# A change to a kernel

A Trainium2 kernel in Tile. Each change is traced through the code before it is run; then its result is given, and at the end why.

## The inputs

From the reference program:

~~~python
kernel_name = 'mk_conv_preact_d2_conv_nchw96_fb47f2'
~~~

The reference program's inputs, by name, type and shape:

~~~text
x: float32 [8, 96, 128, 128]
L0_conv_W_is: float32 [384, 96, 1, 3]
L0_conv_b_is: float32 [384]
L0_conv_W_ss: float32 [384, 96, 3]
L0_conv_b_ss: float32 [384]
L1_conv_dec_filters: float32 [384, 1, 6, 6]
L1_conv_rec_w: float32 [96, 4, 6, 6]
L1_conv_ln_w: float32 [96]
L1_conv_ln_b: float32 [96]
L1_conv_se_w1: float32 [18, 288]
L1_conv_se_b1: float32 [18]
L1_conv_se_w2: float32 [288, 18]
L1_conv_se_b2: float32 [288]
L1_conv_in_proj_w: float32 [384, 96]
L1_conv_conv_w: float32 [192, 1, 3, 3]
L1_conv_conv_b: float32 [192]
L1_conv_x_proj_w: float32 [4, 38, 192]
L1_conv_dt_w: float32 [4, 192, 6]
L1_conv_dt_b: float32 [4, 192]
L1_conv_A_logs: float32 [768, 16]
L1_conv_Ds: float32 [768]
L1_conv_out_norm_w: float32 [192]
L1_conv_out_norm_b: float32 [192]
L1_conv_out_proj_w: float32 [96, 192]
~~~

## The kernel

This version passes the check below. Parts that the changes do not touch are left out, as marked.

~~~python
from contextlib import ExitStack
import concourse.bass as bass
import concourse.tile as tile
from concourse import mybir
from concourse._compat import with_exitstack
F32 = mybir.dt.float32
AF = mybir.ActivationFunctionType
ALU = mybir.AluOpType
AX = mybir.AxisListType
PSUM = bass.MemoryType.PSUM
DRAM = bass.MemoryType.DRAM
B, C, H, W = 8, 96, 128, 128
H2, W2 = H // 2, W // 2
L = H2 * W2
DI = 192
NS = 16
NG = 3
# ... lines 18 to 28 stand in the diff
    mv = small.tile([C, B, 2], F32, name=f"mv_{tag}")
    for b in range(B):
# ... lines 31 to 44 left out
    nc.scalar.activation(std, gv_ps, AF.Sqrt, bias=eps[:C])
# ... lines 46 to 48 left out
def forward_kernel(ctx: ExitStack, tc: tile.TileContext, i, out):
# ... lines 50 to 57 left out
    u_d = per_image("u_d", [2, DI, L])
    sz_d = per_image("sz_d", [DI, L])
    bc_d = per_image("bc_d", [4, 2 * NS, L])
    dt_d = per_image("dt_d", [128, L])
    yf_d = per_image("yf_d", [128, 3, L])
    y_d = per_image("y_d", [2, DI, L])
# ... lines 64 to 69 left out
    with ExitStack() as s:
        wp = s.enter_context(tc.tile_pool(name="l0w", bufs=1))
        blk = s.enter_context(tc.tile_pool(name="l0blk", bufs=2))
# ... lines 73 to 81 left out
        def place(lanes, chunk, src):
            for m in range(3):
                nc.sync.dma_start(wq[lanes, chunk, m, 0:96], src[:, m, :])
                nc.sync.dma_start(wq[lanes, chunk, m, 96:128], src[:, 3, 32 * m:32 * m + 32])
# ... lines 86 to 105 left out
            xb = blk.tile([128, B, RB * W], F32, name="xb")
# ... lines 107 to 111 left out
        with tc.tile_pool(name="gn0ps", bufs=2, space=PSUM) as ps:
# ... lines 113 to 125 left out
        ps = s.enter_context(tc.tile_pool(name="l0ps", bufs=2, space=PSUM))
        for k in range(NBLK):
            rows = slice(k * RB, (k + 1) * RB)
            xb = blk.tile([128, B, RB * W], F32, name="xb")
# ... lines 130 to 183 left out
        with tc.tile_pool(name="gn1ps", bufs=2, space=PSUM) as pn:
# ... lines 185 to 193 left out
    with ExitStack() as s:
        wp = s.enter_context(tc.tile_pool(name="bw", bufs=1))
# ... lines 196 to 206 left out
        with tc.tile_pool(name="setup", bufs=1) as su, tc.tile_pool(name="setps", bufs=1, space=PSUM) as sps:
# ... lines 208 to 214 left out
            wl = su.tile([128, 2, NG, 3, 3, 4], F32, name="wl")
# ... lines 216 to 241 left out
            wl = su.tile([128, 2, NG, 3, 3, 4], F32, name="wl2")
# ... lines 243 to 263 left out
            w0 = su.tile([C, 2 * DI], F32, name="w0")
# ... lines 265 to 276 left out
            nc.sync.dma_start(cwb, i["conv_w"].unsqueeze(0).to_broadcast([C + 1, 9, DI]))
            nc.vector.tensor_tensor(wc[:, :, 0:DI], cwb, w1n[:, 0:DI].unsqueeze(1).to_broadcast([C + 1, 9, DI]), ALU.mult)
            cb = su.tile([C + 1, DI], F32, name="cb")
            nc.sync.dma_start(cb[C:C + 1, :], i["conv_b"].rearrange("d o -> o d"))
# ... lines 281 to 290 stand in the diff
        xw = wp.tile([128, 2, 2, 128], F32, name="xw")
        nc.vector.memset(xw, 0.0)
        for odr in range(2):
            bc0, dt0 = (0, 64) if odr == 0 else (64, 0)
            for kk in range(2):
                k = odr + 2 * kk
                for part_i, (d0, m) in enumerate(((0, 128), (128, 64))):
# ... lines 298 to 304 left out
        ident = wp.tile([128, 128], F32, name="ident")
        nc.sync.dma_start(ident, i["ident"])
        dtrow = [64, 0, 96, 32]
        dw = wp.tile([128, 2, 3, 128], F32, name="dw")
# ... lines 309 to 313 left out
        av = wp.tile([128, 2, 3, NS], F32, name="av")
        for k in range(4):
            r, p, h0 = dtrow[k], k // 2, k % 2
            nc.sync.dma_start(onecol[r + 6:r + 7, h0:h0 + 1], one)
            for q in range(3):
                ds = slice(64 * ((q + h0) % 3), 64 * ((q + h0) % 3) + 64)
                hs = slice(64 * h0, 64 * h0 + 64)
# ... lines 321 to 326 stand in the diff
        on = wp.tile([128, 128], F32, name="on")
        nc.vector.memset(on, 1.0 / DI)
        ceny = wp.tile([128, 2, DI], F32, name="ceny")
        nc.vector.memset(ceny, 0.0)
        for part_i, (d0, m) in enumerate(parts):
            nc.sync.dma_start(ceny[0:m, part_i, d0:d0 + m], i["ident"][0:m, 0:m])
        nc.vector.tensor_scalar_add(ceny, ceny, -1.0 / DI)
        dsk = wp.tile([128, 2, 4], F32, name="dsk")
        dsum = wp.tile([128, 2], F32, name="dsum")
        onw = wp.tile([128, 2, 2], F32, name="onw")
        wo = wp.tile([128, 2, C], F32, name="wo")
        wow = wp.tile([128, 2, 2, C], F32, name="wow")
        for part_i, (d0, m) in enumerate(parts):
# ... lines 340 to 362 left out
        nc.vector.tensor_scalar_mul(b2n, b2n, -1.0)
        xps = [wp.tile([C + 1, 18, W2 + 2], F32, name=f"xp{t}") for t in range(2)]
# ... lines 365 to 373 stand in the diff
        pinned = {}
        seen = [len(tc.nc.cur_bb.bb.instructions)]
        def pin():
            traced = tc.nc.cur_bb.bb.instructions
            for ins in traced[seen[0]:]:
                prev = pinned.get(ins.engine)
                if prev is not None:
                    tc.add_manual_dep(ins, prev.name, mybir.DependencyInfo(
                        mybir.DependencyClass.NoSync, mybir.DependencyReason.DATA), reason="order of the slots")
                pinned[ins.engine] = ins
            seen[0] = len(traced)
        class Job:
            def __init__(self, due, gen, after=(), take=(), give=(), urgent=0):
                self.due, self.rank, self.gen, self.after = due, due - urgent, gen, list(after)
                self.take, self.give = take, give
                self.started, self.done, self.at = False, False, 0
            def advance(self, now):
                self.at = now
                self.next = next(self.gen, None)
                if self.next is None:
# ... lines 394 to 400 stand in the diff
            return all(free[r] >= names.count(r) for r in names)
        def write(left, engines, full):
            moved = True
            while moved:
                moved = False
                for job in list(jobs):
                    if job.due > now[0] or not all(a.done and a.at < now[0] for a in job.after):
                        continue
                    if not job.started:
                        if not takes(job.take):
                            continue
                        for r in job.take:
                            free[r] -= 1
                        job.started = True
                        job.advance(now[0] - 99)
                        job.at = now[0] - 99
                    while not job.done:
                        eng, us, wait, take, give = job.next
                        if eng not in engines or now[0] < job.at + wait or not takes(take):
# ... lines 420 to 423 left out
                        for r in take:
                            free[r] -= 1
                        held = give
                        job.advance(now[0])
                        for r in held:
                            free[r] += 1
                        moved = True
                    if job.done:
                        jobs.remove(job)
        def add(due, gen, after=(), take=(), give=(), urgent=0):
            job = Job(due, gen, after, take, give, urgent)
            jobs.append(job)
            jobs.sort(key=lambda j: j.rank)
            return job
        EARLY, LATE = ("SP", "PE", "ACT"), ("DVE", "POOL")
        BANK, SHORT, NONE = ("bank",), ("short",), ()
        def hasten(job):
            if not job.done:
                job.due, job.rank = min(job.due, now[0]), -1e9
                for a in job.after:
                    hasten(a)
        def drain(until):
            for job in until:
                hasten(job)
            jobs.sort(key=lambda j: j.rank)
            while not all(j.done for j in until):
                big = dict(SP=1e9, PE=1e9, ACT=1e9, DVE=1e9, POOL=1e9)
                write(dict(big), EARLY, big)
                write(dict(big), LATE, big)
                now[0] += 1
                pin()
        def analysis(b, begin, end):
            part = io.tile([96, GW, H2 // 16], F32, name="part")
            llss, us, made, was = {}, {}, {}, {}
            NJ = H2 // 16
            def due(j, o=0.0):
                return begin + (end - begin) * (j + o) / (NJ + 1)
            def bands(j, g):
                yield "SP", 0, 0, NONE, NONE
                if g % 3 == 0:
                    llss[j, g // 3] = short("lls")
# ... lines 465 to 471 stand in the diff
                for px in range(2):
                    yield "ACT", 1.15, (3 if px == 0 else 0), (("ph",) if px == 0 else NONE), (("raw",) if px else NONE)
                    if px == 0:
                        ph = io.tile([128, 9, W2 + 2], F32, name="ph")
                    p = slice(64 * px, 64 * px + 64)
                    nc.scalar.activation(ph[p, :, 1:W2 + 1], raw[p, :, px::2], AF.Identity,
                                         scale=scr[p, g, b:b + 1], bias=bir[p, g, b:b + 1])
# ... lines 479 to 493 left out
            def norm(j, oy):
                yield "PE", 1.72, 1, BANK, NONE
                pm = ps.tile([C, 512], F32, name="pm", tag="mm")
                for hf in range(2):
                    nc.tensor.matmul(pm, cen[:, hf, oy, :], llss[j, hf][0:C], start=(hf == 0), stop=(hf == 1))
                yield "ACT", 0.6, 1, NONE, NONE
                sq = short("sq")
                nc.scalar.activation(sq[0:C], pm, AF.Square)
                yield "DVE", 0.68, 0, NONE, BANK
                xc = short("xc")
                nc.vector.tensor_copy(xc[0:C], pm)
                yield "PE", 0.86, 1, BANK, NONE
                pv = ps.tile([C, 512], F32, name="pv", tag="mm")
                nc.tensor.matmul(pv, om, sq[0:C], start=True, stop=True)
                yield "ACT", 1.25, 1, NONE, NONE
                nc.scalar.activation(pv, pv, AF.Ln, bias=eps[:C])
                nc.scalar.activation(pv, pv, AF.Exp, scale=-0.5)
                yield "DVE", 0.8, 0, NONE, BANK
                xp, other = xps[j % 2], xps[(j + 1) % 2]
                x3, v3 = (t.rearrange("p (r w) -> p r w", w=W2) for t in (xc[0:C], pv))
                nc.vector.tensor_mul(xp[0:C, 1 + oy:17 + oy:2, 1:W2 + 1], x3, v3)
                r, k, inside = (0, 0, j > 0) if oy == 0 else (17, 7, j < NJ - 1)
                nc.gpsimd.memset(xp[C:C + 1, r, 1:W2 + 1], 1.0 if inside else 0.0)
                if inside:
                    nc.vector.tensor_mul(other[0:C, 17 - r, 1:W2 + 1], x3[:, k], v3[:, k])
                else:
                    nc.gpsimd.memset(xp[0:C, r, :], 0.0)
# ... lines 521 to 529 left out
            def project(j, part_i):
                d0, m = parts[part_i]
                xp, r = xps[j // 2 % 2], j % 2 * 8
                pc = None
                for t0 in range(0, 9, 3):
                    yield "PE", 2.6, (1 if t0 == 0 else 0), (BANK if t0 == 0 else NONE), NONE
                    if t0 == 0:
                        pc = ps.tile([128, 8, W2], F32, name="pc", tag="mm")
                    for tap in range(t0, t0 + 3):
                        ty, tx = divmod(tap, 3)
                        nc.tensor.matmul(pc, wc[:, tap, d0:d0 + 128], xp[:, r + ty:r + ty + 8, tx:tx + W2],
                                         start=(tap == 0), stop=(tap == 8))
# ... lines 542 to 548 stand in the diff
                if part_i == 1:
                    yield "SP", 0, 0, NONE, NONE
                    nc.sync.dma_start(sz_d[b][128:192, 512 * j:512 * j + 512], u[64:128])
            def gate(j):
                yield "PE", 0.86, 1, BANK, NONE
                pz = ps.tile([128, 8, W2], F32, name="pz", tag="mm")
# ... lines 555 to 559 left out
            def x_proj(odr, rhs, at):
                bp, dp = (slice(0, 64), slice(64, 128)) if odr == 0 else (slice(64, 128), slice(0, 64))
                yield "PE", 1.72, 1, BANK, NONE
                px = ps.tile([128, 512], F32, name="px", tag="mm")
                for part_i, (d0, m) in enumerate(parts):
                    nc.tensor.matmul(px, xw[0:m, odr, part_i, :], rhs[part_i], start=(part_i == 0), stop=(part_i == 1))
                yield "ACT", 0.68, 1, NONE, BANK
                bcs = short("bcs")
                nc.scalar.activation(bcs, px, AF.Identity, bias=onecol[:, odr:odr + 1])
                yield "ACT", 1.0, 0, NONE, NONE
# ... lines 570 to 590 stand in the diff
                nc.vector.tensor_reduce(pooled, part, AX.X, ALU.add)
                yield "PE", 0.9, 1, BANK, NONE
                p1 = ps.tile([18, 1], F32, name="p1", tag="mm")
                for g in range(GW):
                    nc.tensor.matmul(p1, w1[:, g, :], pooled[:, g:g + 1], start=(g == 0), stop=(g == GW - 1))
                yield "ACT", 0.25, 1, NONE, BANK
                hs = io.tile([18, 1], F32, name="hs")
                nc.scalar.activation(hs, p1, AF.Relu, bias=b1)
                for g in range(GW):
# ... lines 600 to 603 left out
                    at = attn[:, g, b:b + 1]
                    nc.scalar.activation(at, p2, AF.Exp, scale=-1.0, bias=b2n[:, g:g + 1])
                    nc.scalar.activation(at, at, AF.Ln, bias=1.0)
                    nc.scalar.activation(at, at, AF.Exp, scale=-1.0)
            def put(at, gen, **more):
                return add(at, gen, urgent=60, **more)
            ends, last_bands = [], []
            normed, rows, old = {}, {}, []
# ... lines 612 to 618 stand in the diff
                gt = put(at(0.2), gate(j), after=normed[j // 2], take=SHORT * 2, give=SHORT * 2)
# ... lines 620 to 630 stand in the diff
                bd = []
                for g in range(GW):
                    bd.append(put(due(j, 0.16 * g), bands(j, g), after=[bd[g - g % 3]] if g % 3 else [],
                                  take=SHORT * (1 if g % 3 else 2) + ("raw", "wa"), give=SHORT))
                last_bands.extend(bd)
                before = [t for k in (2 * j - 4, 2 * j - 3) for t in rows.get(k, ())]
                n0 = put(due(j + 1), norm(j, 0), after=[*bd, *before, *(normed[j - 1] if j else [])],
                         take=SHORT * 2, give=SHORT * 2)
                n1 = put(due(j + 1, 0.05), norm(j, 1), after=[*bd, *before, n0] , take=SHORT * 2, give=SHORT * 4)
                normed[j] = [n0, n1]
                if j > 0:
                    conv(2 * j - 1)
                conv(2 * j)
            conv(2 * NJ - 1)
            return ends, put(due(NJ), attention(), after=last_bands)
        def synthesis(b, begin, end, after):
# ... lines 647 to 654 left out
            def block(g, j):
                cs = slice(16 * g, 16 * g + 16)
                yield "SP", 0, 0, NONE, NONE
                ph = (io.tile([128, 9, W2 + 2], F32, name="ph").rearrange("p r w -> p (r w)")
# ... lines 659 to 662 left out
                if j == H2 // 16 - 1:
                    nc.gpsimd.memset(ph[:, 8, :], 0.0)
                for oy in range(2):
                    m0, m1 = max(8 * j - 1 + oy, 0), min(8 * j + 8 + oy, H2 // 2)
                    t = m0 - (8 * j - 1 + oy)
                    p = 64 * oy
# ... lines 669 to 675 stand in the diff
                pd = None
                for k, ty in enumerate((0, 1)):
                    yield "PE", 2.6, (3 if k == 0 else 0), (BANK if k == 0 else NONE), NONE
                    if k == 0:
                        pd = ps.tile([128, 8, W2], F32, name="pd", tag="mm")
# ... lines 681 to 693 left out
            done, wt = [], {}
            for g in range(GW):
                at = lambda j: begin + (end - begin) * (nb * g + j) / (nb * GW)
                wt[g] = add(at(-2), weights(g), after=[*after, *(done[-2 * nb:-nb] if g > 1 else [])])
                for j in range(nb):
                    done.append(add(at(j), block(g, j), after=[*after, wt[g]], take=("raw", "ph"), give=("raw",)))
            return done
# ... lines 701 to 752 stand in the diff
                yield "SP", 0, 1, NONE, NONE
                nc.sync.dma_start(ll_d[b][:, o], lo[0:C])
# ... lines 755 to 799 stand in the diff
                                      bc_d[b][2 * p + h0, 2 * n0:2 * n0 + 2 * GN, c * CH:c * CH + CH].unsqueeze(0)
# ... lines 801 to 839 stand in the diff
        def y_out(b, c, q, y):
            yield "PE", 0.7, 1, BANK, NONE
            pt = ps.tile([128, CH], F32, name="pt", tag="mm")
            for t in range(CH // 128):
                nc.tensor.matmul(pt[:, 128 * t:128 * t + 128], y[:, 128 * t:128 * t + 128], ident,
                                 is_transpose=True, skip_group_check=True, start=(t == 0),
                                 stop=(t == CH // 128 - 1))
            yield "ACT", 0.92, 1, NONE, NONE
            nc.scalar.copy(y[0:64], pt[0:64])
# ... lines 849 to 965 stand in the diff
    import numpy as np
    a = {k: np.asarray(v) for k, v in inp.items()}
# ... lines 968 to 1018 left out
~~~

## The check

Each version is built for the chip and then run in the instruction-level simulator with its race detector on. The run must end, and the outputs must be finite and agree with the reference within bounds. A version can fail by a data race, a semaphore race, a deadlock, NaN or inf, wrong values, a read of memory that it has not written, or a refusal by the build. The simulator fills memory that was never written with NaN and refuses most reads of bytes that still belong to an earlier tile. Tile gives a tile its slot at its first write; tiles of one tag take their slots in the order in which the code first writes them, while other ready work may be reordered; a deadlock over slots is found when the kernel is built. The race detector takes semaphore waits and drains, with what follows from them, as order. Queue order serves between TensorE's matmuls and transposes, except in the row-tile case below; on another engine it does not order a compute instruction's write after an earlier compute instruction's read, whatever the distance. It also counts as data races, when nothing orders them, two engines on one PSUM bank and 32-partition quadrant, reads included; two matmuls from different row tiles of one tiling mode into one bank and quadrant; and two Pool instructions in which different Q7 cores both read or both write the same 16 partitions, the cores being counted from each operand's start partition. A wait on an engine's compute instruction covers its earlier compute instructions. Most reads of SBUF or PSUM bytes last written under another tensor's name are refused, padding included.

## Change 1, to the kernel above

~~~diff
--- before.py
+++ after.py
@@ -18,11 +18,11 @@
 RB = 4
 NBLK = H // RB
 GW = 6
-HALF = 32
+TURN = 16
 CH = 512
 NCHK = L // CH
 GN = 2
-NSHORT = 12
+NSHORT = 10
 GN_EPS = 1e-5
 LN_EPS = 1e-5
 def group_norm_affine(nc, small, psum, gmat, eps, stats, scale, bias, tag):
@@ -281,10 +281,10 @@
             nc.vector.tensor_add(wc[C:C + 1, 4, 0:DI], wc[C:C + 1, 4, 0:DI], cb[C:C + 1, :])
         sg = s.enter_context(tc.tile_pool(name="bsg", bufs=NSHORT))
         io = s.enter_context(tc.tile_pool(name="bio", bufs=2))
-        bcp = s.enter_context(tc.tile_pool(name="bbc", bufs=3))
+        bcp = s.enter_context(tc.tile_pool(name="bbc", bufs=6))
         sp = s.enter_context(tc.tile_pool(name="bs", bufs=2))
-        psh = s.enter_context(tc.tile_pool(name="bpsh", bufs=3, space=PSUM))
-        psy = s.enter_context(tc.tile_pool(name="bpsy", bufs=1, space=PSUM))
+        psh = s.enter_context(tc.tile_pool(name="bpsh", bufs=2, space=PSUM))
+        psy = s.enter_context(tc.tile_pool(name="bpsy", bufs=2, space=PSUM))
         ps = s.enter_context(tc.tile_pool(name="bps", bufs=2, space=PSUM))
         def short(name):
             return sg.tile([128, 512], F32, name=name, tag="short")
@@ -321,6 +321,7 @@
                 nc.sync.dma_start(dw[r:r + 6, p, q, hs], i["dt_wT"][k, :, ds])
                 nc.sync.dma_start(dw[r + 6:r + 7, p, q, hs], i["dt_b"][k, ds, :].rearrange("d o -> o d"))
                 nc.sync.dma_start(av[hs, p, q, :], i["A_logs"][k, ds, :])
+        nc.vector.tensor_scalar_max(av, av, -60.0)
         nc.scalar.activation(av, av, AF.Exp)
         nc.vector.tensor_scalar_mul(av, av, -1.0)
         parts = ((0, 128), (128, 64))
@@ -365,9 +366,9 @@
         for t in xps:
             nc.vector.memset(t, 0.0)
             nc.vector.memset(t[C:C + 1, :, 1:W2 + 1], 1.0)
-        turn_u = wp.tile([128, W2, HALF], F32, name="turn_u")
-        turn_y = wp.tile([128, H2, HALF], F32, name="turn_y")
-        turn_r = wp.tile([128, H2, HALF], F32, name="turn_r")
+        turn_u = wp.tile([128, W2, TURN], F32, name="turn_u")
+        turn_y = wp.tile([128, H2, TURN], F32, name="turn_y")
+        turn_r = wp.tile([128, H2, TURN], F32, name="turn_r")
         tc.no_sync_barrier()
         nc.scalar.preload_act_table_set("natural_log_exp_and_others")
         tc.no_sync_barrier()
@@ -394,7 +395,7 @@
                     self.done = True
                     for r in self.give:
                         free[r] += 1
-        free = dict(bank=2, short=NSHORT, raw=3, ph=2, wa=2)
+        free = dict(bank=2, short=NSHORT, raw=2, ph=2, wa=2)
         jobs = []
         now = [0]
         def takes(names):
@@ -465,7 +466,7 @@
                 lls = llss[j, g // 3]
                 wa = io.tile([128, 6, 128], F32, name="wa")
                 nc.sync.dma_start(wa.rearrange("p t c -> p (t c)"), wa_d[:, 6 * 128 * g:6 * 128 * g + 6 * 128])
-                raw = io.tile([128, 9, W], F32, name="raw", bufs=3)
+                raw = io.tile([128, 9, W], F32, name="raw")
                 for px in range(2):
                     nc.sync.dma_start(raw[64 * px:64 * px + 64],
                                       x1_d[b, g, :, :, 8 * j:8 * j + 9, :].rearrange("q c t w -> (q c) t w"))
@@ -542,7 +543,7 @@
                 yield from silu(pc.rearrange("p r w -> p (r w)"), f"u{j}{part_i}")
                 u = made[f"u{j}{part_i}"]
                 yield "ACT", 1.45, 1, NONE, NONE
-                hl = 8 * j % HALF
+                hl = 8 * j % TURN
                 turn = (turn_u if part_i == 0 else turn_r)[0:m, :, hl:hl + 8]
                 nc.scalar.copy(turn.rearrange("p w h -> p h w"), u[0:m].rearrange("p (h w) -> p h w", w=W2))
                 nc.scalar.dma_start(u_d[b][0, d0:d0 + m, 512 * j:512 * j + 512], u[0:m])
@@ -570,21 +571,22 @@
                 for dst, src in ((bc_d[b][odr], bcs[bp.start:bp.start + 32]),
                                  (bc_d[b][odr + 2], bcs[bp.start + 32:bp.start + 64]),
                                  (dt_d[b][dp], bcs[dp])):
-                    nc.scalar.dma_start(at(dst), src if odr == 0 else src.rearrange("p (w h) -> p w h", h=HALF))
+                    nc.scalar.dma_start(at(dst), src if odr == 0 else src.rearrange("p (w h) -> p w h", h=TURN))
             def rows_done(j):
                 yield from x_proj(0, [made.pop(f"u{j}0"), made.pop(f"u{j}1")[0:64]],
                                   lambda d: d[:, 512 * j:512 * j + 512])
-            def columns(half, c):
-                nw = 512 // HALF
+            def columns(part, c):
+                nw = 512 // TURN
                 yield from x_proj(
                     1, [turn_u[:, nw * c:nw * c + nw, :].rearrange("p w h -> p (w h)"),
                         turn_r[0:64, nw * c:nw * c + nw, :].rearrange("p w h -> p (w h)")],
-                    lambda d: d.rearrange("r (w h) -> r w h", h=H2)[:, nw * c:nw * c + nw, HALF * half:HALF * half + HALF])
-            def turned(half):
+                    lambda d: d.rearrange("r (w h) -> r w h", h=H2)[:, nw * c:nw * c + nw, TURN * part:TURN * part + TURN])
+            def turned(part):
                 yield "ACT", 0.68, 1, NONE, NONE
-                dst = u_d[b][1].rearrange("d (w h) -> d w h", h=H2)[:, :, HALF * half:HALF * half + HALF]
+                dst = u_d[b][1].rearrange("d (w h) -> d w h", h=H2)[:, :, TURN * part:TURN * part + TURN]
                 nc.scalar.dma_start(dst[0:128], turn_u)
                 nc.scalar.dma_start(dst[128:192], turn_r[0:64])
+                yield "SP", 0, 8, NONE, NONE
             def attention():
                 yield "DVE", 0.15, 1, NONE, NONE
                 pooled = io.tile([96, GW], F32, name="pooled")
@@ -612,7 +614,7 @@
             def conv(j):
                 nonlocal old
                 at = lambda o: due(j // 2 + 1, 0.5 * (j % 2) + 0.5 * o + 0.25)
-                first = list(old) if j % 4 == 0 else []
+                first = list(old) if j % 2 == 0 else []
                 seen = [*normed[j // 2], *(normed[j // 2 + 1] if j % 2 and j // 2 + 1 < NJ else [])]
                 pr = [put(at(0.3 * q), project(j, q), after=[*seen, *first], take=SHORT * 2, give=SHORT)
                       for q in range(2)]
@@ -620,11 +622,11 @@
                 rd = put(at(0.6), rows_done(j), after=pr, take=SHORT, give=SHORT * 3)
                 rows[j] = [*pr, gt]
                 ends.extend([*pr, gt, rd])
-                if j % 4 == 3:
-                    group = [p for t in range(j - 3, j + 1) for p in rows[t]]
-                    td = put(at(0.65), turned(j // 4), after=group)
-                    cl = [put(at(0.7 + 0.1 * c), columns(j // 4, c), after=group, take=SHORT, give=SHORT)
-                          for c in range(4)]
+                if j % 2:
+                    group = [*rows[j - 1], *rows[j]]
+                    td = put(at(0.62), turned(j // 2), after=group)
+                    cl = [put(at(0.65 + 0.1 * c), columns(j // 2, c), after=group, take=SHORT, give=SHORT)
+                          for c in range(2)]
                     old = [td, *cl]
                     ends.extend(old)
             for j in range(NJ):
@@ -669,7 +671,7 @@
                     nc.sync.dma_start(ph[p:p + 48, t:t + m1 - m0].rearrange("p r w -> p (r w)"),
                                       hi_d[b][g, 48 - 48 * oy:96 - 48 * oy, m0 * W2:m1 * W2])
                     nc.sync.dma_start(ph[p + 48:p + 64, t:t + m1 - m0], llv[:, m0:m1, 1 - oy, :])
-                xr = io.tile([128, 9, W], F32, name="raw", bufs=3)[0:64, 0:8]
+                xr = io.tile([128, 9, W], F32, name="raw")[0:64, 0:8]
                 for k in range(2):
                     nc.sync.dma_start(xr[32 * k:32 * k + 32], x1_d[b, g, 2 - 2 * k:4 - 2 * k, :, 8 * j + k:8 * j + k + 8, :]
                                       .rearrange("q c t w -> (q c) t w"))
@@ -701,52 +703,53 @@
         def output(b, begin, end, after):
             def block(j):
                 o = slice(512 * j, 512 * j + 512)
-                yz, sq, zt, uo = [], [], [], []
-                yield "SP", 0, 0, NONE, NONE
+                ys, zs = [], []
+                t, u = None, None
                 for part_i, (d0, m) in enumerate(parts):
-                    yr, yk, u, z = short("yr"), short("yk"), short("uo"), short("zo")
-                    nc.sync.dma_start(yr[0:m], y_d[b][0, d0:d0 + m, o])
-                    nc.sync.dma_start(yk[0:m], y_d[b][1, d0:d0 + m, o])
+                    yield "SP", 0, (1 if part_i else 0), NONE, NONE
+                    if part_i == 0:
+                        t, u = short("t"), short("uo")
+                    y, z = short("ysum"), short("zo")
+                    nc.sync.dma_start(y[0:m], y_d[b][0, d0:d0 + m, o])
+                    nc.sync.dma_start(t[0:m], y_d[b][1, d0:d0 + m, o])
                     nc.sync.dma_start(u[0:m], u_d[b][0, d0:d0 + m, o])
                     nc.sync.dma_start(z[0:m], sz_d[b][d0:d0 + m, o])
-                    yz.append(yr), sq.append(yk), zt.append(z), uo.append(u)
-                for part_i, (d0, m) in enumerate(parts):
-                    yield "POOL", 1.3, (3 if part_i == 0 else 0), NONE, NONE
-                    nc.gpsimd.tensor_add(yz[part_i][0:m], yz[part_i][0:m], sq[part_i][0:m])
-                for part_i, (d0, m) in enumerate(parts):
+                    ys.append(y), zs.append(z)
+                    yield "POOL", 1.3, 3, NONE, NONE
+                    nc.gpsimd.tensor_add(y[0:m], y[0:m], t[0:m])
                     yield "DVE", 1.0, 1, NONE, NONE
-                    u, yr = uo[part_i], yz[part_i]
-                    nc.vector.scalar_tensor_tensor(yr[0:m], u[0:m], dsum[0:m, part_i:part_i + 1], yr[0:m],
+                    nc.vector.scalar_tensor_tensor(y[0:m], u[0:m], dsum[0:m, part_i:part_i + 1], y[0:m],
                                                    ALU.mult, ALU.add)
+                sq, g = (t, ys[1]), (u, ys[0])
                 for part_i, (d0, m) in enumerate(parts):
                     yield "PE", 1.72, 1, BANK, NONE
                     pf = ps.tile([m, 512], F32, name="pf", tag="mm")
                     for k_i, (_, k) in enumerate(parts):
-                        nc.tensor.matmul(pf, ceny[0:k, k_i, d0:d0 + m], yz[k_i][0:k],
+                        nc.tensor.matmul(pf, ceny[0:k, k_i, d0:d0 + m], ys[k_i][0:k],
                                          start=(k_i == 0), stop=(k_i == 1))
                     yield "ACT", 0.6, 1, NONE, NONE
                     nc.scalar.activation(sq[part_i][0:m], pf, AF.Square)
                     yield "DVE", 0.68, 0, NONE, BANK
-                    nc.vector.tensor_mul(uo[part_i][0:m], pf, zt[part_i][0:m])
-                yield "PE", 1.72, 1, BANK, SHORT * 2
+                    nc.vector.tensor_mul(g[part_i][0:m], pf, zs[part_i][0:m])
+                yield "PE", 1.72, 1, BANK, NONE
                 pv = ps.tile([C, 512], F32, name="pv", tag="mm")
                 for part_i, (d0, m) in enumerate(parts):
                     nc.tensor.matmul(pv, on[0:m, 0:C], sq[part_i][0:m], start=(part_i == 0), stop=(part_i == 1))
                 yield "ACT", 1.3, 1, NONE, BANK
-                rs, lo = yz
+                rs, lo = sq
                 nc.scalar.activation(rs[0:C], pv, AF.Ln, bias=eps[:C])
                 nc.scalar.activation(rs[0:C], rs[0:C], AF.Exp, scale=-0.5)
                 yield "PE", 1.72, 0, BANK, NONE
                 po = ps.tile([C, 512], F32, name="po", tag="mm")
                 for part_i, (d0, m) in enumerate(parts):
-                    nc.tensor.matmul(po, wow[0:m, part_i, 0, :], uo[part_i][0:m],
+                    nc.tensor.matmul(po, wow[0:m, part_i, 0, :], g[part_i][0:m],
                                      start=(part_i == 0), stop=(part_i == 1))
                 yield "DVE", 0.68, 1, NONE, BANK
                 nc.vector.tensor_mul(lo[0:C], po, rs[0:C])
                 yield "PE", 1.72, 1, BANK, NONE
                 pq = ps.tile([C, 512], F32, name="pq", tag="mm")
                 for part_i, (d0, m) in enumerate(parts):
-                    nc.tensor.matmul(pq, wow[0:m, part_i, 1, :], zt[part_i][0:m],
+                    nc.tensor.matmul(pq, wow[0:m, part_i, 1, :], zs[part_i][0:m],
                                      start=(part_i == 0), stop=(part_i == 1))
                 yield "DVE", 0.68, 1, NONE, BANK
                 nc.vector.tensor_add(lo[0:C], pq, lo[0:C])
@@ -755,45 +758,74 @@
             done = []
             for j in range(L // 512):
                 done.append(add(begin + (end - begin) * j / (L // 512), block(j), after=[*after, *done[-1:]],
-                                take=SHORT * 8, give=SHORT * 6))
+                                take=SHORT * 6, give=SHORT * 6))
             return done
         order = [(p, c) for p in range(2) for c in (range(NCHK) if p == 0 else reversed(range(NCHK)))]
         chunks = [(b, p, c) for b in range(B) for p, c in order]
-        NBC = NS // GN
-        SLOTS = 3 * NBC
+        PASS = NS // GN // 2
+        SLOTS = 6 * PASS
         IMAGE = SLOTS * len(order)
         total = SLOTS * len(chunks)
-        inputs = {}
-        def delta(ci, due, after):
+        NBLOCKS = 2 * PASS * len(chunks)
+        def place(s):
+            ci, slot = divmod(s, SLOTS)
+            r, q, k = slot // (3 * PASS), slot // PASS % 3, slot % PASS
+            return ci, r, q, 2 * PASS * ci + PASS * r + k, GN * (PASS * r + k)
+        def edges(ci):
+            return (0, CH - 1) if chunks[ci][1] == 0 else (CH - 1, 0)
+        def is_first(ci):
+            return ci % NCHK == 0
+        def is_last(ci):
+            return ci % NCHK == NCHK - 1
+        inputs, carries, dts = {}, {}, {}
+        def load_dt(ci):
+            b, p, c = chunks[ci]
+            yield "SP", 0, 0, NONE, NONE
+            dts[ci] = sp.tile([128, CH], F32, name="dt")
+            nc.sync.dma_start(dts[ci], dt_d[b][:, c * CH:(c + 1) * CH])
+        def softplus(ci, q):
             b, p, c = chunks[ci]
             cs = slice(c * CH, (c + 1) * CH)
-            dt = sp.tile([128, CH], F32, name="dt")
-            du = sp.tile([128, 3, CH], F32, name="du")
-            dl = sp.tile([128, 3, CH], F32, name="dl")
-            def load():
-                yield "SP", 0, 0, NONE, NONE
-                nc.sync.dma_start(dt, dt_d[b][:, cs])
-                nc.sync.dma_start(du[0:64], u_d[b][0, :, cs].rearrange("(q d) l -> d q l", d=64))
-                nc.sync.dma_start(du[64:128, 0:2], u_d[b][1, 64:192, cs].rearrange("(q d) l -> d q l", d=64))
-                nc.sync.dma_start(du[64:128, 2], u_d[b][1, 0:64, cs])
-            def softplus(q):
-                yield "PE", 0.86, 1, BANK, NONE
-                pt = ps.tile([128, CH], F32, name="pt", tag="mm")
-                nc.tensor.matmul(pt, dw[:, p, q, :], dt, start=True, stop=True)
-                yield "ACT", 1.85, 1, NONE, NONE
-                nc.scalar.activation(dl[:, q], pt, AF.Abs)
-                nc.scalar.activation(dl[:, q], dl[:, q], AF.Exp, scale=-1.0)
-                nc.scalar.activation(dl[:, q], dl[:, q], AF.Ln, bias=1.0)
-                yield "DVE", 0.68, 0, NONE, BANK
-                nc.vector.scalar_tensor_tensor(dl[:, q], pt, 0.0, dl[:, q], ALU.max, ALU.add)
-                yield "POOL", 1.28, 1, NONE, NONE
-                nc.gpsimd.tensor_mul(du[:, q], du[:, q], dl[:, q])
-            ld = add(due, load(), after, urgent=1000)
-            return dl, du, [add(due + 4 + 4 * q, softplus(q), [ld], urgent=1000) for q in range(3)]
-        bcts, xbs, das, pys = {}, {}, {}, {}
+            yield "SP", 0, 0, NONE, NONE
+            du = sp.tile([128, CH], F32, name="du", bufs=5)
+            qc = (q + 1) % 3
+            nc.sync.dma_start(du[0:64], u_d[b][0, 64 * q:64 * q + 64, cs])
+            nc.sync.dma_start(du[64:128], u_d[b][1, 64 * qc:64 * qc + 64, cs])
+            yield "PE", 0.86, 4, BANK, NONE
+            pt = ps.tile([128, CH], F32, name="pt", tag="mm")
+            nc.tensor.matmul(pt, dw[:, p, q, :], dts[ci], start=True, stop=True)
+            yield "ACT", 1.85, 1, NONE, NONE
+            dl = sp.tile([128, CH], F32, name="dl", bufs=5)
+            nc.scalar.activation(dl, pt, AF.Abs)
+            nc.scalar.activation(dl, dl, AF.Exp, scale=-1.0)
+            nc.scalar.activation(dl, dl, AF.Ln, bias=1.0)
+            yield "DVE", 0.68, 0, NONE, BANK
+            nc.vector.scalar_tensor_tensor(dl, pt, 0.0, dl, ALU.max, ALU.add)
+            yield "POOL", 1.28, 1, NONE, NONE
+            nc.gpsimd.tensor_mul(du, du, dl)
+            inputs[ci, q] = [dl, du, None]
+        def border(ci, q):
+            b, p, c = chunks[ci]
+            e0 = edges(ci)[0]
+            yield "ACT", 0.25, 1, NONE, NONE
+            dl = inputs[ci, q][0]
+            if not is_first(ci):
+                ac = inputs[ci, q][2] = sp.tile([128, NS], F32, name="ac", bufs=6)
+                nc.scalar.activation(ac, av[:, p, q, :], AF.Exp, scale=dl[:, e0:e0 + 1])
+            yield "POOL", 0.4, 0, NONE, NONE
+            if not is_first(ci):
+                nc.gpsimd.tensor_mul(ac, ac, carries[b, p][:, q, :])
+            nc.gpsimd.memset(dl[:, e0:e0 + 1], 1e30)
+        ready = {}
+        def prepare(ci, q, after=()):
+            start = {0: 3, 1: 8, 2: 2 * PASS * 2 + 1}[q] + SLOTS * (ci - 1)
+            sf = add(now0[0] + start, softplus(ci, q), [*after, dt_job[ci]], urgent=1000)
+            at = SLOTS * (ci - 1) + 3 * PASS + PASS * (q + 1) + 1
+            ready[ci, q] = add(now0[0] + at, border(ci, q), [sf], urgent=1500)
+        bcts, xbs, das, pys, sums, parts_y = {}, {}, {}, {}, {}, {}
         def load_bc(k):
-            if k < NBC * len(chunks):
-                (b, p, c), n0 = chunks[k // NBC], GN * (k % NBC)
+            if k < NBLOCKS:
+                (b, p, c), n0 = chunks[k // (2 * PASS)], GN * (k % (2 * PASS))
                 bct = bcts[k] = bcp.tile([128, 2 * GN, CH], F32, name="bct")
                 for h0 in range(2):
                     nc.sync.dma_start(bct[64 * h0:64 * h0 + 64],
@@ -801,39 +833,48 @@
                                       .to_broadcast([64, 2 * GN, CH]))
         def product(s):
             if s < total:
-                if not all(j.done for j in inputs[s // SLOTS][2]):
-                    drain(inputs[s // SLOTS][2])
+                ci, r, q, k, n0 = place(s)
+                if not ready[ci, q].done:
+                    drain([ready[ci, q]])
+                dl, du, ac = inputs[ci, q]
                 xb = xbs[s] = sp.tile([128, GN, CH], F32, name="xb", bufs=5)
-                nc.gpsimd.tensor_mul(xb, inputs[s // SLOTS][1][:, s % 3, :].unsqueeze(1).to_broadcast([128, GN, CH]),
-                                     bcts[s // 3][:, 0:GN])
-        def decay(i):
-            s, j = divmod(i, GN)
+                nc.gpsimd.tensor_mul(xb, du.unsqueeze(1).to_broadcast([128, GN, CH]), bcts[k][:, 0:GN])
+                if ac is not None:
+                    e0 = edges(ci)[0]
+                    nc.gpsimd.tensor_add(xb[:, :, e0], xb[:, :, e0], ac[:, n0:n0 + GN])
+        def decay(s):
             if s < total:
-                (b, p, c), q, n = chunks[s // SLOTS], s % 3, GN * (s % SLOTS // 3) + j
-                da = das[i] = psh.tile([128, CH], F32, name="da")
-                nc.scalar.activation(da, inputs[s // SLOTS][0][:, q, :], AF.Exp, scale=av[:, p, q, n:n + 1])
-        def scan(s, j, carry):
-            (b, p, c), q, n = chunks[s // SLOTS], s % 3, GN * (s % SLOTS // 3) + j
-            st = 1 if p == 0 else -1
-            da, xb = das[GN * s + j], xbs[s]
-            h = xb[:, j] if by_pool(s) else da
-            nc.vector.tensor_tensor_scan(h[:, ::st], da[:, ::st], xb[:, j, ::st],
-                                         0.0 if carry is None else carry[:, q, n:n + 1], ALU.mult, ALU.add)
+                ci, r, q, k, n0 = place(s)
+                p = chunks[ci][1]
+                da = das[s] = psh.tile([128, GN, CH], F32, name="da")
+                for j in range(GN):
+                    nc.scalar.activation(da[:, j], inputs[ci, q][0], AF.Exp, scale=av[:, p, q, n0 + j:n0 + j + 1])
         def by_pool(s):
-            return s % 6 == 0
-        sums = {}
+            return s % (3 * PASS) in (0, PASS)
+        def scan(s):
+            st = 1 if chunks[s // SLOTS][1] == 0 else -1
+            da, xb, h = (t.rearrange("p j l -> p (j l)")[:, ::st]
+                         for t in (das[s], xbs[s], xbs[s] if by_pool(s) else das[s]))
+            nc.vector.tensor_tensor_scan(h, da, xb, 0.0, ALU.mult, ALU.add)
         def add_up(s):
-            if s in sums:
-                hc, n0 = sums.pop(s)
-                if n0 == 0:
-                    pys[s // SLOTS, s % 3] = psy.tile([128, CH], F32, name=f"py{s % 3}")
-                py = pys[s // SLOTS, s % 3]
-                for j in range(GN):
-                    for t in range(CH // 128):
-                        nc.tensor.matmul(py[:, 128 * t:128 * t + 128], hc[:, j, 128 * t:128 * t + 128],
-                                         ident, is_transpose=True, skip_group_check=True,
-                                         start=(n0 + j == 0 and t == 0),
-                                         stop=(n0 + j == NS - 1 and t == CH // 128 - 1))
+            if s not in sums:
+                return
+            hc = sums.pop(s)
+            ci, r, q, k, n0 = place(s)
+            key = ci, r, q
+            start = key not in pys
+            if start:
+                pys[key] = psy.tile([128, CH], F32, name="py")
+            for j in range(GN):
+                for t in range(CH // 128):
+                    nc.tensor.matmul(pys[key][:, 128 * t:128 * t + 128], hc[:, j, 128 * t:128 * t + 128],
+                                     ident, is_transpose=True, skip_group_check=True,
+                                     start=(start and j == 0 and t == 0),
+                                     stop=(s % PASS == PASS - 1 and j == GN - 1 and t == CH // 128 - 1))
+            if r == 1 and s % PASS == PASS - 2:
+                for y in parts_y.pop((ci, q)):
+                    nc.tensor.matmul(pys[key], ident, y, start=False, stop=False, skip_group_check=True)
+        stored, back, quarter, turns, flushed, ys = {}, {}, [], [], [], []
         def y_store(b, c, q, y):
             yield "ACT", 0.34, 0, NONE, NONE
             nc.scalar.dma_start(yf_d[b][:, q, c * CH:(c + 1) * CH], y)
@@ -849,117 +890,118 @@
             nc.scalar.dma_start(y_d[b][0, 64 * q:64 * q + 64, c * CH:(c + 1) * CH], y[0:64])
             yield "ACT", 1.05, 0, NONE, BANK
             turn = (turn_y[64:128], turn_r[64:128], turn_y[0:64])[q]
-            wl = CH // H2 * c % HALF
+            wl = CH // H2 * c % TURN
             nc.scalar.copy(turn[:, :, wl:wl + CH // H2].rearrange("d h w -> d w h"),
                            pt[64:128].rearrange("p (w h) -> p w h", h=H2))
         def flush(b, c):
             yield "ACT", 0.68, 1, NONE, NONE
             w0 = CH // H2 * c
-            dst = y_d[b][1].rearrange("d (h w) -> d h w", w=W2)[:, :, w0:w0 + HALF]
+            dst = y_d[b][1].rearrange("d (h w) -> d h w", w=W2)[:, :, w0:w0 + TURN]
             nc.scalar.dma_start(dst[0:128], turn_y)
             nc.scalar.dma_start(dst[128:192], turn_r[64:128])
+            yield "SP", 0, 8, NONE, NONE
         def forward_sum(ci, b, c, q):
             yield "SP", 0, 0, NONE, NONE
             yf = sp.tile([128, CH], F32, name="yf")
             nc.sync.dma_start(yf, yf_d[b][:, q, c * CH:(c + 1) * CH])
-            yield "PE", 0.86, 4, NONE, NONE
-            nc.tensor.matmul(pys[ci, q], ident, yf, start=False, stop=False, skip_group_check=True)
-        ends, att = analysis(0, 0, 0)
-        inputs[0] = delta(0, 0, ends)
-        drain([*ends, att, *inputs[0][2]])
-        analysed = {0: (ends, att)}
-        turns, outs = [], []
-        for k in range(2):
-            load_bc(k)
-        for s in range(3):
-            product(s)
-        for i in range(2):
-            decay(i)
-        stored, back, half, turns, flushed, ys = {}, {}, [], [], [], []
+            parts_y.setdefault((ci, q), []).append(yf)
         def evacuate(s):
-            b, p, c = chunks[(s - 1) // SLOTS]
-            q, ci = (s - 1) % 3, (s - 1) // SLOTS
-            if p == 1 and not back[ci][q].done:
-                drain([back[ci][q]])
-            users = [y for y in ys[-3:-2] if not y.done]
+            ci, r, q, _, _ = place(s)
+            b, p, c = chunks[ci]
+            py = pys.pop((ci, r, q))
+            if r == 0:
+                y = sp.tile([128, CH], F32, name="half", bufs=3)
+                nc.scalar.copy(y, py)
+                parts_y.setdefault((ci, q), []).append(y)
+                return
+            users = [y for y in ys[-2:-1] if not y.done]
             if users:
                 drain(users)
-            y = sp.tile([128, CH], F32, name="y", bufs=3)
-            nc.scalar.copy(y, pys.pop((ci, q)))
+            y = sp.tile([128, CH], F32, name="y", bufs=2)
+            nc.scalar.copy(y, py)
             if p == 0:
                 stored[b, c, q] = add(now[0], y_store(b, c, q, y), urgent=2000)
                 ys.append(stored[b, c, q])
                 return
-            half.append(add(now[0], y_out(b, c, q, y), after=flushed[-1:], urgent=2000))
-            turns.append(half[-1])
-            ys.append(half[-1])
-            if q == 2 and c % (NCHK // 2) == 0:
-                flushed.append(add(now[0], flush(b, c), after=list(half), urgent=2000))
+            quarter.append(add(now[0], y_out(b, c, q, y), after=flushed[-1:], urgent=2000))
+            turns.append(quarter[-1])
+            ys.append(quarter[-1])
+            if q == 2 and c * CH // H2 % TURN == 0:
+                flushed.append(add(now[0], flush(b, c), after=list(quarter), urgent=2000))
                 turns.append(flushed[-1])
-                half.clear()
+                quarter.clear()
+        now0, dt_job = [0], {}
+        ends, att = analysis(0, 0, 0)
+        dt_job[0] = add(0, load_dt(0), ends, urgent=1000)
+        for q in range(3):
+            prepare(0, q, ends)
+            hasten(ready[0, q])
+        drain([*ends, att, *(ready[0, q] for q in range(3))])
+        analysed = {0: (ends, att)}
+        for k in range(6):
+            load_bc(k)
+        for s in range(3):
+            product(s)
+        decay(0)
+        now0[0] = now[0]
         for s in range(total):
-            ci, slot = divmod(s, SLOTS)
+            ci, r, q, kb, n0 = place(s)
             b, p, c = chunks[ci]
-            step = ci % len(order)
-            first, last = step % NCHK == 0, step % NCHK == NCHK - 1
-            q, n0 = slot % 3, GN * (slot // 3)
             if by_pool(s - 2):
                 add_up(s - 2)
             if not by_pool(s - 1):
                 add_up(s - 1)
-            if s and (slot - 1) % SLOTS >= SLOTS - 3:
-                evacuate(s)
-            if q == 0:
-                load_bc(s // 3 + 2)
+            if s and not by_pool(s - 1) and not is_last((s - 1) // SLOTS):
+                pc, _, pq, _, pn = place(s - 1)
+                nc.scalar.copy(carries[chunks[pc][0], chunks[pc][1]][:, pq, pn:pn + GN], das[s - 1][:, :, edges(pc)[1]])
+            das.pop(s - 1, None)
+            decay(s + 1)
+            if s and s % PASS == 0:
+                evacuate(s - 1)
+            slot, step = s % SLOTS, ci % len(order)
             if slot == 0:
                 if step == 0:
                     if b > 0:
-                        outs = output(b - 1, now[0] + 4, now[0] + 0.2 * IMAGE, turns)
+                        outs = output(b - 1, now[0] + 4, now[0] + 0.25 * IMAGE, turns)
                         synthesis(b - 1, now[0] + 0.2 * IMAGE, now[0] + 0.97 * IMAGE, [*outs, analysed[b - 1][1]])
                     turns = []
                     if b + 1 < B:
                         analysed[b + 1] = analysis(b + 1, now[0] + 4, now[0] + 0.82 * IMAGE)
+                if is_first(ci):
+                    carries[b, p] = sp.tile([128, 3, NS], F32, name="carry")
                 if ci + 1 < len(chunks):
-                    inputs[ci + 1] = delta(ci + 1, now[0], analysed[b + 1][0] if step + 1 == len(order) else [])
-                if first:
-                    carry = sp.tile([128, 3, NS], F32, name="carry")
+                    after = analysed[b + 1][0] if step + 1 == len(order) else []
+                    now0[0] = now[0] - s
+                    dt_job[ci + 1] = add(now[0], load_dt(ci + 1), after, urgent=1000)
+                    for t in range(3):
+                        prepare(ci + 1, t, after)
                 if p == 1:
-                    bk = back[ci] = []
-                    for t in range(3):
-                        bk.append(add(now[0] + 6 + 4 * t, forward_sum(ci, b, c, t),
-                                      after=[stored[b, c, t], *(bk[t - 2:t - 1] if t > 1 else [])],
-                                      urgent=1000))
+                    back[ci] = [add(now[0] + 8 + PASS * t, forward_sum(ci, b, c, t), after=[stored[b, c, t]], urgent=1000)
+                                for t in range(3)]
+            if p == 1 and r == 1 and slot % PASS == 0 and not back[ci][q].done:
+                drain([back[ci][q]])
             pool = by_pool(s)
-            decay(GN * (s + 1))
-            full = dict(SP=1e9, PE=1.4 if pool else 2.6, ACT=0.7 if pool else 1.9, DVE=0.7, POOL=1.3)
+            full = dict(SP=1e9, PE=1.4 if pool else 2.2, ACT=0.7 if pool else 1.8, DVE=0.7, POOL=1.3)
             left = dict(full)
             write(left, EARLY, full)
-            for j in range(GN):
-                scan(s, j, None if first else carry)
+            scan(s)
             product(s + 3)
-            bct, xb = bcts[s // 3], xbs.pop(s)
-            e = CH - 1 if p == 0 else 0
+            bct, xb = bcts[kb], xbs.pop(s)
             if pool:
-                decay(GN * (s + 1) + 1)
-                if not last:
-                    nc.gpsimd.tensor_copy(carry[:, q, n0:n0 + GN], xb[:, :, e])
+                if not is_last(ci):
+                    nc.gpsimd.tensor_copy(carries[b, p][:, q, n0:n0 + GN], xb[:, :, edges(ci)[1]])
                 nc.gpsimd.tensor_mul(xb, xb, bct[:, GN:2 * GN])
-                hc = xb
+                sums[s] = xb
             else:
-                hc = sp.tile([128, GN, CH], F32, name="hc")
-                for j in range(GN):
-                    da = das.pop(GN * s + j)
-                    nc.vector.tensor_mul(hc[:, j], da, bct[:, GN + j])
-                    if not last:
-                        nc.scalar.copy(carry[:, q, n0 + j:n0 + j + 1], da[:, e:e + 1])
-                    if j == 0:
-                        decay(GN * (s + 1) + 1)
-            sums[s] = hc, n0
+                hc = sums[s] = sp.tile([128, GN, CH], F32, name="hc")
+                nc.vector.tensor_mul(hc, das[s], bct[:, GN:2 * GN])
+            if q == 2:
+                load_bc(kb + 6)
             write(left, LATE, full)
             now[0] += 1
             pin()
         add_up(total - 1)
-        evacuate(total)
+        evacuate(total - 1)
         outs = output(B - 1, now[0], now[0], turns)
         drain(synthesis(B - 1, now[0], now[0], [*outs, analysed[B - 1][1]]))
 def _layouts(inp):
~~~

### Trace

1. Hunks in order.
   - HALF 32 becomes TURN 16; NSHORT 12 becomes 10.
   - `bcp` goes from 3 to 6 buffers; `psh` 3 to 2, `psy` 1 to 2.
   - `av` is clamped at -60 before Exp.
   - `turn_u`, `turn_y`, `turn_r` are halved; `raw` goes to 2 in tile and count.
   - `columns`, `turned`, `conv` and `flush` work in parts of 16, `turned` and `flush` with a trailing SP wait of 8.
   - `output` takes 6 shorts instead of 8, reusing `t` and `u`.
   - The scan section is rewritten: per-q `du`/`dl`, `border`, `ac`, one scan over both states, order (r, q, k), `half` partial sums, carries by `border`.

2. Constants: NCHK = 8, PASS = 4, SLOTS = 24, NBLOCKS = 8 per chunk. `place(0)` gives r0 q0 block 0; slot 13 gives r1 q0 k1, block 5, n0 = 10; slot 23 gives r1 q2 block 7, n0 = 14. All 16 states are covered for each q.

3. PSUM: `da` is now [128, 2, 512] F32, 4 KiB, two banks. 2*2 + 2 + 2 = 8 banks, exactly full. Each ACT write `da[:, j]` and each matmul stays in one bank. The scan reads one PSUM and one SBUF tensor, which the Trainium skill's PSUM page allows (at most one tensor input from PSUM).

4. Does one flat scan leak state j=0 into j=1? `memset(dl[:, e0:e0 + 1], 1e30)` precedes decay. av = -exp(A_log) with A_log >= -60, so |av| >= 8.7e-27 and the exponent is at most -8.7e3: Exp gives 0. In reverse, `[::st]` begins at j=1, l=511, and e0 = 511 for p = 1. The multiplier is 0 at each segment start and the state is finite, so no NaN arises.

5. The true edge values: `du` is multiplied by `dl` in softplus before border runs (`after [sf]`), and `ac = exp(av*dl[e0])` is read on ACT before the POOL memset. `product` then adds `ac*carry` at e0. That equals a*h_prev + x. For first chunks `ac` is None. `av` is filled for all p, q and halves by the k loop, so the clamp reads written data.

6. Is the carry complete when border reads it? For q=0 the last carry comes from slot 15, copied at the head of slot 16; border is due at 12+4+1 = 17. For q=1: head of 20, due 21. For q=2: head of the next chunk's slot 0, due 25. It is ordered only by ticks: a drain adding two ticks in mid-chunk would let border read too early. Candidates follow.

7. Drains:
   - `ready[ci,0]` is needed at slot 21: softplus due 3, PE from 7, border 17.
   - `ready[ci,1]` is needed at slot 25: softplus 8, border 21.
   - `ready[ci,2]` is needed at slot 29: SP at 17, PE 21, ACT 22 or later, POOL a tick later, border from 25. Four slots of slack, urgency 1000 to 1500.
   - `forward_sum` is due 8, 12, 16 and checked at 12, 16, 20; one SP step each.
   - `users = ys[-2:-1]` has eight slots or more.
   
   At an image's end the next chunk is first, reads no carry, and `now0` is reset at slot 0. The budget lines 420 to 423 are left out; on the printed counts no mid-chunk drain is forced.

8. Carry overwrite: chunk ci writes q=1 at slot 4 and q=2 at the head of slot 9; border is done by product at slots 1 and 5. The old values are read first.

9. `da` slots: at iteration s the copy from `das[s-1]` precedes `decay(s + 1)`, which takes that slot; scan and `hc` of s-1 are already traced. No cycle with two buffers.

10. `xb`, 5 buffers: at iteration s+1 after a pool slot s, tiles s to s+4 are live, five. Tile s+5 is first written at iteration s+2, after s's last use, `add_up(s - 2)` at its head, and after the scan of s+1. Enough.

11. `bct`, 6 buffers: blocks 0 to 5 first; block 6 is loaded at slot 8 after block 0's last `hc` use, and block 7 at slot 9. Products need block 6 at slot 11 and block 7 at slot 12. The next image's block 0 loads at slot 10 of the last chunk, tick 370 of 384; analysis ends near 0.82*384*1.025 = 323, a margin of some 47 ticks.

12. `du`/`dl`, 5 buffers: (ci,2) takes the slot of (ci-1,0). The last product of that is traced at slot 12 and the last decay at the head of 14; `du` is requested at 17, `dl` later. `dt` and `ac` have spare slots.

13. `py`, two buffers: allocated when k=0 is added up, evacuated at s%4 == 0. Pool k=0 is added at s+2 before k=1, so `start` falls on the true first. `stop` falls on k=3, added last. Parts join at k=2 with start=False, after all four column blocks set their bits. `half` for q is made at slots 4, 8, 12 and popped at 15, 19, 23: three buffers suffice. `yf` from slot 16 reuses q0's, read at 15. `pop((ci, q))` always finds `half`.

14. `output`: `t` and `u` are refilled for part 1 after the POOL add and the DVE use. `sq = (t, ys[1])`: `ys[1]` is overwritten only after the part 1 matmul. `g = (u, ys[0])` likewise. rs = t and lo = ys[1] are written after `pv`. Six shorts are first written, six given back.

15. Shorts at 10: in analysis, two waiting bands hold 4 `lls` and two convs 4 tiles; 2 remain, and rows_done and columns need 1 each. Output takes six at once and asks for no more, so it finishes. No trace-time cycle.

16. TURN: nw = 32, two columns calls cover 64 widths; odd j closes 16 rows. In flush c = 7 fills 8 to 15, c = 6 fills 0 to 7 and stores w0 = 48 to 63. The next even j's fill waits on `old`, and each `y_out` fill on `flushed[-1:]`.

17. SBUF: +24 KiB `bct`, +6 `half`, -12 turns, -4 shorts, -4.5 `raw`, -4 du/dl, -2 `y`: about +3.5 KiB, plus `ac`. The total cannot be formed from the printed lines.

18. Weighing: nothing printed fails on every schedule. The riskiest new access is border's read of `carries[b, p][:, q, :]`, closed by the due tick `3 * PASS + PASS * (q + 1) + 1` against the copy at the head of the slot before. Early border reads through drift would give F or E; space is a smaller doubt. A pass is expected.

Verdict before the run: it passes the check (chance of passing: 70 in 100).

### Result

The version produced NaN or inf.

~~~text
NonfiniteError: bc_d2_94 has 32768 nan elements, 25%
~~~

## Trying a fix

Step 11 names the load but trusts a margin of 47 ticks, and nothing makes `load_bc` wait for analysis. The message gives 32768 NaN, 25%, so the access has 131072 elements: exactly `[64, 2 * GN, CH]`, one half of a `bct`. In the turned order a block is 8 widths by 64 rows, so 16 missing rows, one `columns` part, make 25%; likely the last part of a later image. `load_bc(kb + 6)` with six buffers reads the next image's block 0 at slot 10 of the last chunk. Only `load_dt` and `softplus` are held by `analysed[b + 1][0]`; their forced drain comes with `product` at slot 21. A repair must write those jobs before the load. Draining at slot 10 would advance ticks while `du` and `dl` of q=0 still have uses, so the new image's loads belong at slot 20. The start drains first, so it needs nothing.

~~~diff
--- before.py
+++ after.py
@@ -944,4 +944,5 @@
             product(s)
         decay(0)
+        waiting = []
         now0[0] = now[0]
         for s in range(total):
@@ -997,5 +998,10 @@
                 nc.vector.tensor_mul(hc, das[s], bct[:, GN:2 * GN])
             if q == 2:
-                load_bc(kb + 6)
+                waiting.append(kb + 6)
+                if step + 1 < len(order) or waiting[0] // (2 * PASS) == ci or r == 1:
+                    if r == 1 and step + 1 == len(order) and b + 1 < B:
+                        drain(analysed[b + 1][0])
+                    while waiting:
+                        load_bc(waiting.pop(0))
             write(left, LATE, full)
             now[0] += 1
~~~

Blocks 0, 1 and 2 of a new image are loaded at slot 20, after every analysis write, and `product` first needs block 0 at slot 21. Their buffers are free by then, and no space is added. A drain there can shift ticks, but the next chunk is first and reads no carry, and q=0 inputs ended by slot 15. Left over are a token jam in the drain and the tick-only border ordering that the NaN may have hidden. Chance of passing: 70 in 100.

The patched version passed the check.

The run confirms that holding the new image's loads until `ends` is drained removes the NaN; the patched version was not run on a chip. The fault is cured. Blocks 0 and 1 give up their prefetch at slots 10 and 11. "after every analysis write" is too wide: `analysed[b + 1][0]` lacks the `attention()` job, which `load_bc` does not need. The border read of `carries` remains ordered only by ticks and could be tied to slots.

## Why change 1 failed

The rule comes from the code: a load of a scratch tensor must be written after the jobs that fill it. Tile can order only accesses that are already written, so a part written after the load comes too late.

The earlier kernel had no explicit wait either. It loaded the next image's first block at slot 18 instead of 10, and had more shorts and `raw` tiles. A chip would be harmed too: the DMA is issued before its producer and fetches whatever DRAM holds.

The trace in hindsight. Step 11 went wrong: "analysis ends near 0.82*384*1.025 = 323, a margin of some 47 ticks". The arithmetic holds for a due time, but `if job.due > now[0]` makes that the earliest start. Completion also waits for `after`, shorts, banks and engine budget. The step asked whether the load was late enough, not what holds it back.

Step 15 looked only for a deadlock over shorts and set aside how long jobs queue. From b = 1, each block of `output(b - 1, ...)` holds six of ten shorts while it runs beside `analysis(b + 1, ...)`, and `synthesis(b - 1, ...)` shares the two `raw` tiles with its bands. Image 2 is the first analysed under that load, which fits the likely reading of the name. No run shown tells which of these delays made the analysis late, and the budget lines 420 to 423 are left out. Every even `conv`, where before only every fourth did, now waits for `old`, including the new 8-tick `yield`.

Step 6 rightly left the border read ordered only by ticks, which a drain advances without slots; step 18 called it closed and ranked it above the load that has no wait. No run shows the border read failing, and the patched version passes with it unchanged. Its own drain falls in an image's last chunk, and the chunk after that reads no carry.

To carry over. When a hand-written scheduler writes a load of a DRAM scratch tensor, look for what makes sure that its producer jobs are written first, be it a drain or a fixed order in the code; a due time bounds the start, not the end. Check it again when a change moves the load earlier or can hold the jobs back.
